# A change to a kernel

A Trainium2 kernel in Tile. Each change is traced through the code before it is run; then its result is given, and at the end why.

## The reference

~~~python
import numpy as np
import jax
import jax.numpy as jnp
def _softmax(x, axis=-1):
    return jax.nn.softmax(x, axis=axis)
def _gelu(x):
    return jax.nn.gelu(x, approximate=True)
def _silu(x):
    return jax.nn.silu(x)
def _sigmoid(x):
    return jax.nn.sigmoid(x)
def _layernorm(x, axis=-1, eps=1e-05):
    m = jnp.mean(x, axis=axis, keepdims=True)
    v = jnp.var(x, axis=axis, keepdims=True)
    return (x - m) / jnp.sqrt(v + eps)
def _scatter_add(tgt, idx, src, axis=0):
    return tgt.at[idx].add(src)
def _segment_sum(src, seg, n):
    return jax.ops.segment_sum(src, seg, n)
kernel_name = 'mk_cond_resid_d1_seqx_r2_4806c4'
def setup_inputs(seed: int=0):
    np.random.seed(seed)
    _w = jnp.asarray
    def _rec_inputs():
        import jax
        import jax.numpy as jnp
        _rk = jax.random.key(seed)
        x = 0.000341 + 1 * jax.random.normal(jax.random.fold_in(_rk, 1), (4, 1024, 512), jnp.float32)
        _lenS = 1024 - jax.random.randint(jax.random.fold_in(_rk, 7), (4,), 0, max(1, 1024 // 4) + 1, jnp.int32)
        _lenS2 = 1024 - jax.random.randint(jax.random.fold_in(_rk, 8), (4,), 0, max(1, 1024 // 4) + 1, jnp.int32)
        cond_512 = -0.003599 + 1.01223 * jax.random.normal(jax.random.fold_in(_rk, 11), (4, 256), jnp.float32)
        return (x, cond_512)
    x, cond_512 = _rec_inputs()
    def _L0_cond_setup():
        import jax, jax.numpy as jnp
        import numpy as np
        B, L, D = (8, 1024, 512)
        key = jax.random.key(seed)
        k0, k1, k2, k3 = jax.random.split(key, 4)
        hidden0 = jax.random.normal(k0, (B, D // 2), dtype=jnp.float32)
        hidden1 = jax.random.normal(k1, (B, D // 2), dtype=jnp.float32)
        x = jax.random.normal(k2, (B, L, D), dtype=jnp.float32)
        W = jax.random.normal(k3, (3 * D, D), dtype=jnp.float32) * (1.0 / np.sqrt(3 * D))
        b = jnp.zeros((D,), dtype=jnp.float32)
        return {'hidden0': hidden0, 'hidden1': hidden1, 'x': x, 'W': W, 'b': b}
    _L0_cond_all = _L0_cond_setup()
    _L0_cond_in = {k: v for k, v in _L0_cond_all.items() if k in ('W', 'b')}
    del _L0_cond_all
    return {'x': x, 'cond_512': cond_512, 'L0_cond_W': _L0_cond_in['W'], 'L0_cond_b': _L0_cond_in['b']}
def reference(x, cond_512, L0_cond_W, L0_cond_b):
    import jax
    import jax.numpy as jnp
    def _L0_cond_ref(hidden0, hidden1, x, W, b):
        import jax, jax.numpy as jnp
        import numpy as np
        B, L, D = (8, 1024, 512)
        hidden = jnp.concatenate([hidden0, hidden1], axis=-1)
        x_mean = jnp.mean(x, axis=1, keepdims=True)
        ones_L = jnp.ones((1, L, 1), dtype=x.dtype)
        fused = jnp.concatenate([x, x_mean * ones_L, hidden[:, None, :] * ones_L], axis=-1)
        relation = jax.nn.relu(jnp.einsum('bld,do->blo', fused, W) + b)
        return relation
    x = x + _L0_cond_ref(cond_512, cond_512, x, L0_cond_W, L0_cond_b)
    return x
_drawn_inputs = setup_inputs
def setup_inputs(seed=0):
    import zlib
    import numpy as np
    out = dict(_drawn_inputs(seed))
    spreads = {'L0_cond_b': (0.0, 0.1)}
    factors = {}
    for name, (base, spread) in spreads.items():
        noise = np.random.default_rng([zlib.crc32(name.encode()), seed]).standard_normal(out[name].shape)
        drawn = base * np.exp(spread * noise) if base else spread * noise
        out[name] = jnp.asarray(drawn.astype(out[name].dtype))
    for name, factor in factors.items():
        out[name] = (out[name] * factor).astype(out[name].dtype)
    return out
~~~

## The kernel

This version passes the check below.

~~~python
from contextlib import ExitStack
import concourse.bass as bass
import concourse.tile as tile
from concourse import mybir
from concourse.masks import make_identity
from concourse._compat import with_exitstack
F32 = mybir.dt.float32
F32R = mybir.dt.float32r
BF16 = mybir.dt.bfloat16
AF = mybir.ActivationFunctionType
ALU = mybir.AluOpType
AX = mybir.AxisListType
PSUM = bass.MemoryType.PSUM
N_WARM = 11
@with_exitstack
def kernel_body(
    ctx: ExitStack,
    tc: tile.TileContext,
    x: bass.AP,
    cond: bass.AP,
    W: bass.AP,
    b: bass.AP,
    out: bass.AP,
):
    nc = tc.nc
    B, L, D = x.shape
    H = cond.shape[1]
    P = 128
    Q = 32
    NQ = P // Q
    J = D // P
    KH = H // P
    T = 512
    NB = T // Q
    GR = L // T
    NG = B * GR
    HT = T // 2
    HB = NB // 2
    NZ = 6
    LEAD = 11
    const = ctx.enter_context(tc.tile_pool(name="const", bufs=1))
    zpool = ctx.enter_context(tc.tile_pool(name="zpool", bufs=NZ))
    spool = ctx.enter_context(tc.tile_pool(name="spool", bufs=J + LEAD))
    small = ctx.enter_context(tc.tile_pool(name="small", bufs=2))
    rpool = ctx.enter_context(tc.tile_pool(name="rpool", bufs=4))
    opool = ctx.enter_context(tc.tile_pool(name="opool", bufs=2))
    ps_o = ctx.enter_context(tc.tile_pool(name="ps_o", bufs=6, space=PSUM))
    ps_x = ctx.enter_context(tc.tile_pool(name="ps_x", bufs=2, space=PSUM))
    ctx.enter_context(tc.manual_schedule())
    xv = x.rearrange("r (g n t) (i d) -> (r g) i t n d", t=Q, n=NB, i=NQ)
    ov = out.rearrange("r (g n t) (i d) -> (r g) i t n d", t=Q, n=NB, i=NQ)
    Wv = W.rearrange("(s i j a) o -> s i a j o", i=NQ, j=J, a=Q)
    def quarter(i):
        return slice(i * Q, (i + 1) * Q)
    ident = const.tile([P, P], F32, name="ident")
    make_identity(nc, ident)
    zs = {}
    def load_x(g, n0=0, n1=NB, engines=(nc.sync,) * 4):
        if g not in zs:
            zs[g] = zpool.tile([P, NB, P], F32, tag="z", name=f"z{g}")
        for i in range(NQ):
            engines[i].dma_start(out=zs[g][quarter(i), n0:n1], in_=xv[g, i, :, n0:n1])
    def load_w(w, s, j0=0, j1=J, engines=(nc.sync,) * 4):
        for i in range(NQ):
            engines[i].dma_start(out=w[quarter(i), j0:j1], in_=Wv[s, i, :, j0:j1])
    both = (nc.sync, nc.sync, nc.scalar, nc.scalar)
    w_x = const.tile([P, J, D], F32, name="w_x")
    w_mean = const.tile([P, J, D], F32, name="w_mean")
    load_x(0, 0, HB, both)
    load_w(w_x, 0, 0, J // 2, both)
    load_w(w_x, 0, J // 2, J)
    c_sb = const.tile([B, H], F32, name="c_sb")
    nc.gpsimd.dma_start(out=c_sb, in_=cond)
    bT = const.tile([P, J], F32, name="bT")
    for i in range(NQ):
        nc.gpsimd.dma_start(
            out=bT[quarter(i)], in_=b.rearrange("(i j a) -> i a j", i=NQ, j=J)[i]
        )
    load_x(0, HB, NB)
    load_x(1)
    load_w(w_mean, 1)
    w_cond = const.tile([P, 2, KH * D], F32, name="w_cond")
    nc.sync.dma_start(
        out=w_cond.rearrange("p s (h o) -> p s h o", h=KH),
        in_=W[2 * D : 3 * D].rearrange("(s h p) o -> p s h o", p=P, h=KH),
    )
    for g in range(2, NZ):
        load_x(g)
    warm = const.tile([P, T], BF16, name="warm")
    nc.vector.memset(warm, 0.0)
    ones = const.tile([P, 1], F32, name="ones")
    nc.vector.memset(ones, 1.0)
    table_warm = const.tile([P, 1], F32, name="table_warm")
    nc.scalar.activation(table_warm, ones, AF.Relu)
    pw = ps_x.tile([P, T], F32, tag="aux", name="pw")
    pt = pw[:, : KH * B].rearrange("p (h b) -> p h b", h=KH)
    cT = const.tile([P, KH, B], F32, name="cT")
    def warm_up(n):
        for _ in range(n):
            nc.tensor.matmul(
                pw[:, KH * B :], lhsT=warm[:, :P], rhs=warm[:, KH * B :], start=True, stop=True
            )
    warm_up(N_WARM - 4)
    for h in range(KH):
        nc.tensor.matmul(
            pt[:, h, :], lhsT=c_sb[:, h * P : (h + 1) * P], rhs=ident[:B, :B],
            start=True, stop=True,
        )
    warm_up(4)
    quarters = const.tile([P, NQ, Q], F32, name="quarters")
    w_hi = const.tile([P, J, D], F32R, name="w_hi")
    w_lo = const.tile([P, J, D], F32R, name="w_lo")
    def given(t):
        return t.rearrange("p (i c a) -> p c i a", i=NQ, c=J)
    def reordered(t):
        return t.rearrange("p (c i a) -> p c i a", c=J, i=NQ)
    def split_w_hi(eng, j):
        out_, in_ = reordered(w_hi[:, j, :]), given(w_x[:, j, :])
        if eng is nc.scalar:
            eng.activation(out_, in_, AF.Copy)
        else:
            eng.tensor_copy(out_, in_)
    def split_w_lo(eng, j):
        eng.tensor_tensor(
            reordered(w_lo[:, j, :]),
            given(w_x[:, j, :]),
            reordered(w_hi[:, j, :].bitcast(F32)),
            ALU.subtract,
        )
    xT, hi, lo, sums = {}, {}, {}, {}
    NS = GR + 1
    def prep_tiles(g):
        r, s = divmod(g, GR)
        if s == 0:
            sums[r] = small.tile([P, J, NS], F32, tag="sums", name=f"sums{r}")
            if r:
                nc.gpsimd.memset(sums[r], 0.0)
        hi[g], lo[g] = [], []
    def turn(g, j, t0=0, t1=T):
        if not t0:
            if g > 1:
                xT[g, j] = ps_x.tile([P, T], F32, tag="aux", name=f"xT{g}_{j}")
            elif not j:
                first = opool.tile([P, J, T], F32, tag="o", name=f"xT{g}")
                for k in range(J):
                    xT[g, k] = first[:, k, :]
            hi[g].append(spool.tile([P, T], F32R, tag="hi", name=f"hi{g}_{j}"))
            lo[g].append(spool.tile([P, T], F32R, tag="lo", name=f"lo{g}_{j}"))
        nc.vector.transpose(
            xT[g, j][:, t0:t1].rearrange("p (n t) -> p n t", t=Q),
            zs[g][:, t0 // Q : t1 // Q, j * Q : (j + 1) * Q],
        )
    def split_hi(g, j, t0=0, t1=T):
        r, s = divmod(g, GR)
        if t0:
            s = NS - 1
        nc.scalar.activation(
            hi[g][j][:, t0:t1], xT[g, j][:, t0:t1], AF.Copy,
            accum_out=sums[r][:, j, s : s + 1],
        )
    def split_lo(g, j, t0=0, t1=T):
        nc.vector.tensor_tensor(
            lo[g][j][:, t0:t1], xT[g, j][:, t0:t1], hi[g][j][:, t0:t1].bitcast(F32),
            ALU.subtract,
        )
    wc = const.tile([P, KH * D], F32, name="wc")
    parts, totals = {}, {}
    def cond_weights(eng):
        eng.tensor_tensor(wc, w_cond[:, 0, :], w_cond[:, 1, :], ALU.add)
    def weigh_cond(r, eng):
        terms = small.tile([P, J + KH, D], F32, tag="terms", bufs=1, name=f"terms{r}")
        for k in range(KH):
            nc.scalar.activation(
                terms[:, J + k, :], wc[:, k * D : (k + 1) * D], AF.Copy,
                scale=cT[:, k, r : r + 1],
            )
        eng.tensor_tensor(terms[:, J, :], terms[:, J, :], terms[:, J + 1, :], ALU.add)
        parts[r] = terms
    def total(r):
        tot = small.tile([P, J], F32, tag="tot", name=f"tot{r}")
        nc.vector.tensor_reduce(tot, sums[r], AX.X, ALU.add)
        nc.vector.tensor_scalar(tot, tot, 1.0 / L, None, ALU.mult)
        totals[r] = tot
    def weigh_mean(r):
        for j in range(J):
            nc.scalar.activation(
                parts[r][:, j, :], w_mean[:, j, :], AF.Copy, scale=totals[r][:, j : j + 1]
            )
    def add_up(r, eng):
        t = parts[r]
        eng.tensor_tensor(t[:, 0:2, :], t[:, 0:2, :], t[:, 2:4, :], ALU.add)
        eng.tensor_tensor(t[:, 0, :], t[:, 0, :], t[:, 1, :], ALU.add)
        eng.tensor_tensor(t[:, 0, :], t[:, 0, :], t[:, J, :], ALU.add)
    def add_partitions(r):
        terms = parts[r]
        turned = terms[:, 1, :]
        nc.vector.transpose(turned, terms[:, 0, :])
        s = small.tile([P, D // Q], F32, tag="s", name=f"s{r}")
        nc.vector.tensor_reduce(s, turned.rearrange("p (k a) -> p k a", a=Q), AX.X, ALU.add)
        parts[r] = s
    biases = {}
    def bias_term(r):
        pb = ps_x.tile([P, NQ, J], F32, tag="aux", name=f"pb{r}")
        nc.tensor.matmul(
            pb.rearrange("p i c -> p (i c)"), lhsT=quarters.rearrange("p i a -> p (i a)"),
            rhs=parts.pop(r), start=True, stop=True,
        )
        t = small.tile([P, J], F32, tag="bias", name=f"bias{r}")
        for i in range(NQ):
            q = quarter(i)
            nc.vector.tensor_tensor(t[q], pb[q, i, :], bT[q], ALU.add)
        biases[r] = t
    def bank(g, c):
        return ps_o.tile([P, T], F32, tag="po", name=f"po{g}_{c}")
    def passes(g):
        return ((w_hi, hi[g]), (w_lo, hi[g]), (w_hi, lo[g]))
    def product(po, g, c, t0=0, t1=T):
        n = 0
        for w, v in passes(g):
            for j in range(J):
                nc.tensor.matmul(
                    po[:, t0:t1], lhsT=w[:, j, c * P : (c + 1) * P], rhs=v[j][:, t0:t1],
                    start=(n == 0), stop=(n == 3 * J - 1),
                )
                n += 1
    def product_in_order(pos, order, t0, t1):
        for n, (w, v, j) in enumerate(order):
            for c in range(J):
                nc.tensor.matmul(
                    pos[c][:, t0:t1], lhsT=w[:, j, c * P : (c + 1) * P], rhs=v[j][:, t0:t1],
                    start=(n == 0), stop=(n == len(order) - 1),
                )
    outs, ys = {}, {}
    def keep(g, c, po):
        y = rpool.tile([P, T], F32, tag="kept", name=f"kept{g}_{c}")
        nc.scalar.activation(y, po, AF.Copy)
        return y
    def relu(g, c, po, t0=0, t1=T):
        y = rpool.tile([P, T], F32, tag="y", name=f"y{g}_{c}_{t0}")
        nc.scalar.activation(
            y[:, t0:t1], po[:, t0:t1], AF.Relu, bias=biases[g // GR][:, c : c + 1]
        )
        ys[g, c, t0] = y
    def turn_back(g, c, t0=0, t1=T):
        if g not in outs:
            outs[g] = opool.tile([P, NB, P], F32, tag="o", name=f"o{g}")
        nc.vector.transpose(
            outs[g][:, t0 // Q : t1 // Q, c * Q : (c + 1) * Q],
            ys.pop((g, c, t0))[:, t0:t1].rearrange("p (n t) -> p n t", t=Q),
        )
    def add_x(eng, g, n0, n1, c=None):
        d = slice(0, P) if c is None else slice(c * Q, (c + 1) * Q)
        o = outs[g][:, n0:n1, d]
        eng.tensor_tensor(o, o, zs[g][:, n0:n1, d], ALU.add)
    def store(g, n0=0, n1=NB, engines=(nc.sync,) * 4):
        for i in range(NQ):
            engines[i].dma_start(out=ov[g, i, :, n0:n1], in_=outs[g][quarter(i), n0:n1])
    prep_tiles(0)
    prep_tiles(1)
    for j in range(J):
        turn(0, j, 0, HT)
        split_hi(0, j, 0, HT)
    split_w_hi(nc.vector, 0)
    split_w_hi(nc.scalar, 1)
    split_lo(0, 0, 0, HT)
    split_lo(0, 1, 0, HT)
    split_w_hi(nc.vector, 3)
    split_w_hi(nc.scalar, 2)
    split_lo(0, 2, 0, HT)
    split_lo(0, 3, 0, HT)
    for j in range(J):
        split_w_lo(nc.vector if j < J // 2 else nc.gpsimd, j)
    for j in range(J):
        turn(0, j, HT, T)
        split_hi(0, j, HT, T)
    for j in range(J):
        split_lo(0, j, HT, T)
    nc.vector.tensor_copy(cT, pt)
    pos = [bank(0, c) for c in range(J)]
    product_in_order(
        pos,
        [(w_hi, hi[0], 0), (w_hi, hi[0], 1), (w_hi, lo[0], 0), (w_hi, lo[0], 1)]
        + [(w_hi, hi[0], 3), (w_hi, hi[0], 2), (w_hi, lo[0], 3), (w_hi, lo[0], 2)]
        + [(w_lo, hi[0], j) for j in range(J)],
        0, HT,
    )
    for j in range(J):
        turn(1, j)
        split_hi(1, j)
    split_lo(1, 0)
    total(0)
    for j in range(1, J):
        split_lo(1, j)
    delta = small.tile([P, Q], F32, tag="delta", bufs=1, name="delta")
    nc.vector.tensor_reduce(
        delta, ident.rearrange("p (i a) -> p a i", i=NQ), AX.X, ALU.add
    )
    nc.vector.tensor_copy(quarters, delta.unsqueeze(1).to_broadcast([P, NQ, Q]))
    product_in_order(pos, [(w, v, j) for w, v in passes(0) for j in range(J)], HT, T)
    cond_weights(nc.vector)
    kept = [keep(0, c, pos[c]) for c in range(J)]
    weigh_cond(0, nc.vector)
    weigh_mean(0)
    add_up(0, nc.vector)
    add_partitions(0)
    waiting = [(0, c, kept[c]) for c in range(J)]
    in_sbuf = {(0, c) for c in range(J)}
    ready, turned = [], []
    todo = [(g, j) for g in range(2, NG) for j in range(J)]
    at = {}
    def split_turned(step):
        while turned:
            g, j = turned.pop(0)
            split_lo(g, j)
            if g % GR == GR - 1:
                r = g // GR
                if j == 0:
                    weigh_cond(r, nc.vector if r == 1 else nc.gpsimd)
                elif j == J - 1:
                    total(r)
                    at.setdefault(step + 1, []).append(lambda r=r: weigh_mean(r))
                    eng, n = (nc.vector, 0) if r == 1 else (nc.gpsimd, 3)
                    at.setdefault(step + 2, []).append(lambda r=r, eng=eng: add_up(r, eng))
                    at.setdefault(step + 2 + n, []).append(lambda r=r: add_partitions(r))
                    at.setdefault(step + 3 + n, []).append(lambda r=r: bias_term(r))
    def turn_back_ready():
        while ready:
            g, c = ready.pop(0)
            turn_back(g, c)
            if c == J - 1:
                add_x(nc.gpsimd, g, 0, HB)
                add_x(nc.gpsimd, g, HB, NB)
                store(g)
                if g + NZ < NG:
                    load_x(g + NZ)
    for g in range(1, NG - 1):
        for c in range(J):
            step = g * J + c
            po = bank(g, c)
            product(po, g, c)
            if step == 2 * J - 1:
                bias_term(0)
            for f in at.pop(step, []):
                f()
            fresh = []
            while waiting and waiting[0][0] // GR in biases and len(fresh) < 2:
                g1, c1, po1 = waiting.pop(0)
                relu(g1, c1, po1)
                fresh.append((g1, c1))
            new = 0
            while todo and new < 2 and todo[0][0] * J + todo[0][1] <= step + LEAD:
                g1, c1 = todo.pop(0)
                if c1 == 0:
                    prep_tiles(g1)
                turn(g1, c1)
                split_hi(g1, c1)
                split_turned(step)
                turned.append((g1, c1))
                new += 1
            if not new:
                split_turned(step)
            turn_back_ready()
            ready += fresh
            held = [n for n, (g1, c1, po1) in enumerate(waiting) if not (g1, c1) in in_sbuf]
            if len(held) > 4:
                g1, c1, po1 = waiting[held[0]]
                waiting[held[0]] = (g1, c1, keep(g1, c1, po1))
                in_sbuf.add((g1, c1))
            waiting.append((g, c, po))
    g = NG - 1
    for t0 in (0, HT):
        n0, n1 = t0 // Q, (t0 + HT) // Q
        for c in range(J):
            po = bank(g, c)
            product(po, g, c, t0, t0 + HT)
            turn_back_ready()
            for f in at.pop(g * J + c, []) if not t0 else []:
                f()
            while waiting:
                g1, c1, po1 = waiting.pop(0)
                relu(g1, c1, po1)
                ready.append((g1, c1))
            relu(g, c, po, t0, t0 + HT)
            turn_back(g, c, t0, t0 + HT)
            add_x(nc.vector if t0 and c == J - 1 else nc.gpsimd, g, n0, n1, c)
        store(g, n0, n1, (nc.sync, nc.sync, nc.sync, nc.gpsimd) if t0 else (nc.sync,) * 4)
_INS = ["x", "cond_512", "L0_cond_W", "L0_cond_b"]
_OUTS = [((4, 1024, 512), "float32")]
def kernel(**inputs):
    import numpy as _np
    import concourse.bacc as _bacc
    import concourse.tile as _tile
    from concourse import mybir as _mybir
    from concourse.bass_utils import run_bass_kernel_spmd as _run
    nc = _bacc.Bacc("TRN2", target_bir_lowering=False, num_devices=1)
    arrays, args = {}, []
    for name in _INS:
        a = _np.ascontiguousarray(inputs[name])
        arrays[f"in_{name}_dram"] = a
        args.append(nc.dram_tensor(f"in_{name}_dram", a.shape, _mybir.dt.from_np(a.dtype), kind="ExternalInput").ap())
    for i, (shape, dtype) in enumerate(_OUTS):
        dt = _mybir.dt.from_np(_np.dtype(dtype))
        args.append(nc.dram_tensor(f"out_{i}_dram", shape, dt, kind="ExternalOutput").ap())
    with _tile.TileContext(nc) as tc:
        kernel_body(tc, *args)
    r = _run(nc, [arrays], core_ids=[0])
    return r.results[0]["out_0_dram"]
~~~

## The check

Each version is built for the chip and then run in the instruction-level simulator with its race detector on. The run must end, and the outputs must be finite and agree with the reference within bounds. A version can fail by a data race, a semaphore race, a deadlock, NaN or inf, wrong values, a read of memory that it has not written, or a refusal by the build. The simulator fills memory that was never written with NaN and refuses most reads of bytes that still belong to an earlier tile. Tile gives a tile its slot at its first write; tiles of one tag take their slots in the order in which the code first writes them, while other ready work may be reordered; a deadlock over slots is found when the kernel is built.

## Change 1, to the kernel above

~~~diff
--- before.py
+++ after.py
@@ -167,14 +167,13 @@
     parts, totals = {}, {}
     def cond_weights(eng):
         eng.tensor_tensor(wc, w_cond[:, 0, :], w_cond[:, 1, :], ALU.add)
-    def weigh_cond(r, eng):
+    def weigh_cond(r):
         terms = small.tile([P, J + KH, D], F32, tag="terms", bufs=1, name=f"terms{r}")
         for k in range(KH):
             nc.scalar.activation(
                 terms[:, J + k, :], wc[:, k * D : (k + 1) * D], AF.Copy,
                 scale=cT[:, k, r : r + 1],
             )
-        eng.tensor_tensor(terms[:, J, :], terms[:, J, :], terms[:, J + 1, :], ALU.add)
         parts[r] = terms
     def total(r):
         tot = small.tile([P, J], F32, tag="tot", name=f"tot{r}")
@@ -190,7 +189,8 @@
         t = parts[r]
         eng.tensor_tensor(t[:, 0:2, :], t[:, 0:2, :], t[:, 2:4, :], ALU.add)
         eng.tensor_tensor(t[:, 0, :], t[:, 0, :], t[:, 1, :], ALU.add)
-        eng.tensor_tensor(t[:, 0, :], t[:, 0, :], t[:, J, :], ALU.add)
+        for k in range(KH):
+            eng.tensor_tensor(t[:, 0, :], t[:, 0, :], t[:, J + k, :], ALU.add)
     def add_partitions(r):
         terms = parts[r]
         turned = terms[:, 1, :]
@@ -297,32 +297,32 @@
     )
     nc.vector.tensor_copy(quarters, delta.unsqueeze(1).to_broadcast([P, NQ, Q]))
     product_in_order(pos, [(w, v, j) for w, v in passes(0) for j in range(J)], HT, T)
-    cond_weights(nc.vector)
     kept = [keep(0, c, pos[c]) for c in range(J)]
-    weigh_cond(0, nc.vector)
-    weigh_mean(0)
-    add_up(0, nc.vector)
-    add_partitions(0)
     waiting = [(0, c, kept[c]) for c in range(J)]
     in_sbuf = {(0, c) for c in range(J)}
     ready, turned = [], []
     todo = [(g, j) for g in range(2, NG) for j in range(J)]
-    at = {}
+    at = {
+        J: [lambda: cond_weights(nc.gpsimd)],
+        J + 1: [lambda: weigh_cond(0), lambda: weigh_mean(0)],
+        J + 2: [lambda: add_up(0, nc.vector), lambda: add_partitions(0)],
+        J + 3: [lambda: bias_term(0)],
+    }
     def split_turned(step):
         while turned:
             g, j = turned.pop(0)
             split_lo(g, j)
             if g % GR == GR - 1:
                 r = g // GR
-                if j == 0:
-                    weigh_cond(r, nc.vector if r == 1 else nc.gpsimd)
-                elif j == J - 1:
+                if j == J - 1:
                     total(r)
-                    at.setdefault(step + 1, []).append(lambda r=r: weigh_mean(r))
                     eng, n = (nc.vector, 0) if r == 1 else (nc.gpsimd, 3)
-                    at.setdefault(step + 2, []).append(lambda r=r, eng=eng: add_up(r, eng))
-                    at.setdefault(step + 2 + n, []).append(lambda r=r: add_partitions(r))
-                    at.setdefault(step + 3 + n, []).append(lambda r=r: bias_term(r))
+                    at.setdefault(step + 1, []).extend(
+                        [lambda: weigh_cond(r), lambda: weigh_mean(r)]
+                    )
+                    at.setdefault(step + 2, []).append(lambda: add_up(r, eng))
+                    at.setdefault(step + 2 + n, []).append(lambda: add_partitions(r))
+                    at.setdefault(step + 3 + n, []).append(lambda: bias_term(r))
     def turn_back_ready():
         while ready:
             g, c = ready.pop(0)
@@ -338,10 +338,6 @@
             step = g * J + c
             po = bank(g, c)
             product(po, g, c)
-            if step == 2 * J - 1:
-                bias_term(0)
-            for f in at.pop(step, []):
-                f()
             fresh = []
             while waiting and waiting[0][0] // GR in biases and len(fresh) < 2:
                 g1, c1, po1 = waiting.pop(0)
@@ -359,6 +355,10 @@
                 new += 1
             if not new:
                 split_turned(step)
+            if step in at:
+                split_turned(step)
+            for f in at.pop(step, []):
+                f()
             turn_back_ready()
             ready += fresh
             held = [n for n, (g1, c1, po1) in enumerate(waiting) if not (g1, c1) in in_sbuf]
@@ -379,7 +379,9 @@
             while waiting:
                 g1, c1, po1 = waiting.pop(0)
                 relu(g1, c1, po1)
+                turn_back_ready()
                 ready.append((g1, c1))
+            turn_back_ready()
             relu(g, c, po, t0, t0 + HT)
             turn_back(g, c, t0, t0 + HT)
             add_x(nc.vector if t0 and c == J - 1 else nc.gpsimd, g, n0, n1, c)
~~~

### Trace

1. The diff, hunk by hunk.
   - `weigh_cond` loses its `eng` argument and its add of `terms[:, J]` and `terms[:, J + 1]` (tag "terms", one slot).
   - `add_up` adds both slices `J + k` into `t[:, 0, :]`.
   - The prologue block for r = 0 (cond_weights, weigh_cond, weigh_mean, add_up, add_partitions) moves into `at` at steps 4 to 7. cond_weights moves to GpSimd.
   - `split_turned` queues weigh_cond beside weigh_mean, with lambdas that no longer bind r and eng by default.
   - In the main loop `at` runs after the turns, preceded by an extra `split_turned(step)`. `bias_term(0)` moves there too.
   - The tail adds two `turn_back_ready()` calls (tags "y", "o").

2. The sum. `weigh_cond` writes slices 4 and 5, and `weigh_mean` writes 0 to 3. `add_up` does 0:2 += 2:4, then 0 += 1, then 0 += 4, then 0 += 5. Every slice is written by ACT before it is read, and each is counted once. `add_partitions` then overwrites slice 1, which has already been consumed. The change is only in fp32 rounding order. The total is kept.

3. Late binding: can r or eng change before a lambda runs? Each call of `split_turned` has its own cells. r is assigned only when `g % GR == GR - 1`, and the lambdas are made at j == 3. Any later tile popped in that same call has the next, even g, and assigns nothing to r. `n` is evaluated at once. The cells still hold the right values when the lambdas run.

4. First trips. `todo` holds indices 8 to 31, two per step while index <= step + 11. Step 4 takes 8, 9; step 5 takes 10, 11; step 6 takes 12, 13; step 7 takes 14, 15; step 8 takes 16, 17; step 9 takes 18, 19; step 10 takes 20, 21; from then on one per step, with 31 at step 20.
   - Step 4: GpSimd writes `wc` from `w_cond`, an SBUF add, legal there.
   - Step 5: ACT reads `wc`, `cT` and `totals[0]`, all written earlier in the code.
   - Step 6: Vector runs add_up and add_partitions.
   - Step 7: the extra flush splits (3,3), calling total(1) and filling at[8], at[9], at[10]. Then `bias_term(0)` runs.
   
   No list is appended to while it is being iterated, since new keys start at step + 1.

5. Does any dependent step fall off the schedule? For r = 1, bias comes at step 10. For r = 2, (5,3) is turned at 12 and split at 13, giving keys 14, 15, 18, 19. For r = 3, (7,3) is turned at 20 and split at 21 through `if not new`, giving keys 22, 23, 26, 27. Step 27 is the last of the main loop, so `biases[3]` exists before the tail reads it. Nothing is left behind.

6. "aux" has two PSUM slots. Could `pb` wait on an xT whose split_lo comes later on Vector? `if step in at: split_turned(step)` empties `turned` before `bias_term`, so both xT tiles already have their last reads queued. The next turn finds one slot free from a split and the other from the adds reading `pb`. At step 19, for example, (7,2) is split, then `pb2` is written, then step 20 turns (7,3). No wait runs backwards.

7. Banks of "po" (6) and "kept" (4), now that relu starts a step later.
   - After step 7, `waiting` holds kept (0,0..3) and banks (1,0..3).
   - Step 8: relu (0,0), (0,1); append (2,0).
   - Step 9: bank (2,1) is the sixth live bank. relu (0,2), (0,3). `held` is 5, so keep(1,0) takes the kept slot freed by relu(0,0), which is earlier on the same ACT queue.
   - Step 10: bank (2,2) takes the bank that keep(1,0) freed.
   - Step 12: relu of group 2 begins, `biases[1]` having come at the end of step 10.
   - Steps 17 to 19: group 4 gathers four banks. Step 20 adds a fifth and relu of (4,0), (4,1) begins.
   - Steps 24 to 27: group 6 gathers four, and the tail adds a fifth.
   
   The count never passes six.

8. Loads. turn_back(0,3) comes at step 10, so load_x(6) is issued there; turn(6,0) is at step 13. load_x(7) is issued at step 12; turn(7,0) is at step 17. `zs[g]` exists in time, and each z slot's readers (turn, add_x) precede the load.

9. One-slot and two-slot tags.
   - terms0 is last read at step 6, terms1 written at 8 and last read at 9, terms2 written at 14 and last read at 18, terms3 written at 22.
   - sums2 is written at step 8 over sums0, long totalled; sums3 at 13 over sums1, totalled at 7.
   - bias2 at step 19 follows the last relu of group 1 at 11; bias3 at 27 follows (3,3) at 16.
   - "tot" and "s" follow the same spacing.
   
   Every reuse lies after its last reader.

10. The tail now meets four waiting products rather than two. Would five "y" tiles, with four slots, wait on a later turn_back? At c = 0: relu(6,0); relu(6,1), turn_back(6,0); relu(6,2), turn_back(6,1); relu(6,3), turn_back(6,2). The call after the loop then does turn_back(6,3), add_x and store(6). Only then does relu(7,0) write the fifth y, so its slot's turn_back is already ahead on Vector. o6 and o7 reuse the slots of o4 and o5, whose stores were issued before. The added calls close this.

11. Cross-engine cycles in the main loop. At step 9 Vector's add_up(1) waits on ACT's step 8. At step 10 ACT's relu waits for y slots freed by turn_back at step 9's end on Vector, and Vector's step 9 needs nothing from ACT's step 10. PE's `pb` at step 7 waits for add_partitions(0), queued at step 6, and for banks freed by the keeps. "hi" index s + 11 reuses index s - 4, whose group ends by step s - 1. All waits point to earlier code, and Tile supplies the semaphores.

12. Operands. GpSimd touches only SBUF in cond_weights, add_up and add_x, which matters because the Trainium skill's PSUM page says GpSimd cannot reach PSUM. The Vector adds take at most one PSUM input. No tile grows.

13. Weighing. No fault was found. The riskiest new access is the fifth y at the tail, closed by the `turn_back_ready()` inside the `while waiting` loop and after it; next is the `pb` slot, closed by the flush before `at`. The forecast is that the build finds no slot cycle and the outputs agree.

Verdict before the run: it passes the check (chance of passing: 92 in 100).

### Result

The version passed the check.

## Why change 1 passed

A near version deadlocked:

~~~text
DeadlockException: Deadlock detected!
Tile y7_0_0_1049 (needed by I-1050, InstActivation from kernel.py::240) is waiting for a slot of tag 'y' of pool 'rpool' (bufs=4); all of that tag's slots are held by y6_0_0_1041, y6_1_0_1043, y6_2_0_1045, y6_3_0_1047.
Tile po7_2_1154 (needed by I-1155, InstMatmult from kernel.py::221) is waiting for a slot of tag 'po' of pool 'ps_o' (bufs=6); all of that tag's slots are held by po7_0_1028, po7_0_1120, po7_1_1054, po7_1_1137, po7_2_1082, po7_3_1099.
If the tiles on a line above must be live at the same time, raise bufs= for their tag or give some of them another tag.
  line 404, in kernel: with _tile.TileContext(nc) as tc:
~~~

From that version to this one:

~~~diff
--- before.py
+++ after.py
@@ -380,5 +380,7 @@
                 g1, c1, po1 = waiting.pop(0)
                 relu(g1, c1, po1)
+                turn_back_ready()
                 ready.append((g1, c1))
+            turn_back_ready()
             relu(g, c, po, t0, t0 + HT)
             turn_back(g, c, t0, t0 + HT)
~~~

The change moves the `at` calls below the relu block, so `bias_term(3)` at step 27 comes after that step's relus. No group 6 product can be rectified in the main loop, and four reach the tail; the old kernel left two.

In the tail's first trip, four `relu(g1, c1, po1)` calls fill tag 'y' (`rpool`, `bufs=4`), and `relu(g, c, po, t0, t0 + HT)` asks for a fifth tile. In the near version the only remaining `turn_back_ready()` stood at the top of the next trip, after `turn_back(g, c, t0, t0 + HT)`. In code order, Vector would wait for y7_0 before reading any y6 tile, while ACT waited for a y6 slot to write y7_0. The message prints this: y7_0_0_1049 waits while y6_0_0_1041, y6_1_0_1043, y6_2_0_1045 and y6_3_0_1047 hold all four slots. The 'po' line is likely a consequence: of six group 7 banks, po7_0_1028 awaits the stalled relu itself and the other five await relus behind it.

The two added calls put all four group 6 turn_backs ahead of `relu(7, 0)`, so every slot's reader comes first. The deciding rule is that under `tc.manual_schedule()` each engine issues its instructions in code order; the message agrees with it, though it names the held slots and not the order on Vector. The pass is a simulator result; a chip run is not run.

The trace in hindsight. Step 10 decided it: it counted four waiting products and `relu(7, 0)`, five "y" tiles against four slots, and named the added calls that close the gap, which the near version's message bears out.

Two side statements are false. Step 1 puts the five moved prologue calls at "steps 4 to 7": they take steps 4 to 6, and step 7 holds `bias_term(0)`. Step 7, "Steps 17 to 19: group 4 gathers four banks": `bank(4, 0)` is taken at step 16, so the four come over steps 16 to 19; the limit of six still holds. Step 11, "PE's `pb` at step 7 waits for" ... "banks freed by the keeps", is loose rather than false: `pb` itself has tag "aux" in `ps_x`, and the keeps free tag "po" in `ps_o`, so they delay `pb` through the group 1 products ahead of it on PE.

The pass settles the doubts of steps 6 to 9 and 11 about slots for this build. No step rested on left-out lines.

To carry over. When a change delays what lets queued results drain, recount how many reach the tail against the tag's `bufs`, and check that each slot's last reader is issued before the write that reuses it.
